# Splitting the MoE combine into one-tile steps spread over more positions of the attention schedule

A Trainium2 kernel in raw Bass, reviewed for correctness before it was run.

## The reference

~~~python
import numpy as np
import jax
import jax.numpy as jnp
def _softmax(x, axis=-1):
    return jax.nn.softmax(x, axis=axis)
def _gelu(x):
    return jax.nn.gelu(x, approximate=True)
def _silu(x):
    return jax.nn.silu(x)
def _sigmoid(x):
    return jax.nn.sigmoid(x)
def _layernorm(x, axis=-1, eps=1e-05):
    m = jnp.mean(x, axis=axis, keepdims=True)
    v = jnp.var(x, axis=axis, keepdims=True)
    return (x - m) / jnp.sqrt(v + eps)
def _scatter_add(tgt, idx, src, axis=0):
    return tgt.at[idx].add(src)
def _segment_sum(src, seg, n):
    return jax.ops.segment_sum(src, seg, n)
kernel_name = 'mk_prb_d1_jaxref_r8_0dc7c0'
def setup_inputs(seed: int=0):
    np.random.seed(seed)
    _w = jnp.asarray
    def _L0_attn_setup():
        import jax, jax.numpy as jnp
        import numpy as np
        HEADS = 16
        DIM_HEAD = 64
        RMS_EPS = 1e-12
        key = jax.random.key(seed)
        k1, k2, k3 = jax.random.split(key, 3)
        b, n, dim = (2, 256, 128)
        dim_inner = HEADS * DIM_HEAD
        x = jax.random.normal(k1, (b, n, dim), dtype=jnp.float32)
        gamma = jnp.ones((dim,), dtype=jnp.float32)
        w_qkv = jax.random.normal(k2, (dim, 3 * dim_inner), dtype=jnp.float32) * dim ** (-0.5)
        w_out = jax.random.normal(k3, (dim_inner, dim), dtype=jnp.float32) * dim_inner ** (-0.5)
        return {'x': x, 'gamma': gamma, 'w_qkv': w_qkv, 'w_out': w_out}
    _L0_attn_in = _L0_attn_setup()
    def _L0_ffn_setup():
        import jax, jax.numpy as jnp
        import numpy as np
        B, S, D, F, E = (2, 256, 128, 512, 8)
        LN_EPS = 1e-05
        def _layer_norm(x, gamma, beta):
            mu = jnp.mean(x, axis=-1, keepdims=True)
            var = jnp.mean(jnp.square(x - mu), axis=-1, keepdims=True)
            return (x - mu) * jax.lax.rsqrt(var + LN_EPS) * gamma + beta
        key = jax.random.key(seed)
        ks = jax.random.split(key, 8)
        def xavier(k, shape):
            fan_in, fan_out = (shape[-1], shape[-2])
            a = jnp.sqrt(6.0 / (fan_in + fan_out))
            return jax.random.uniform(k, shape, jnp.float32, -a, a)
        return {'tgt': jax.random.normal(ks[0], (B, S, D), jnp.float32), 'Wr': xavier(ks[1], (E, D)), 'br': jnp.zeros((E,), jnp.float32), 'W1': xavier(ks[2], (E, F, D)), 'b1': jnp.zeros((E, F), jnp.float32), 'W2': xavier(ks[3], (E, D, F)), 'b2': jnp.zeros((E, D), jnp.float32), 'gamma': jnp.ones((D,), jnp.float32), 'beta': jnp.zeros((D,), jnp.float32)}
    _L0_ffn_in = _L0_ffn_setup()
    _d = {'L0_attn_x': _L0_attn_in['x'], 'L0_attn_gamma': _L0_attn_in['gamma'], 'L0_attn_w_qkv': _L0_attn_in['w_qkv'], 'L0_attn_w_out': _L0_attn_in['w_out'], 'L0_ffn_Wr': _L0_ffn_in['Wr'], 'L0_ffn_br': _L0_ffn_in['br'], 'L0_ffn_W1': _L0_ffn_in['W1'], 'L0_ffn_b1': _L0_ffn_in['b1'], 'L0_ffn_W2': _L0_ffn_in['W2'], 'L0_ffn_b2': _L0_ffn_in['b2'], 'L0_ffn_gamma': _L0_ffn_in['gamma'], 'L0_ffn_beta': _L0_ffn_in['beta']}
    _x0 = _d['L0_attn_x']
    _d['L0_attn_x'] = jax.random.normal(jax.random.fold_in(jax.random.key(seed), 1), (4, 1024, 128), dtype=_x0.dtype)
    del _x0
    return _d
def reference(L0_attn_x, L0_attn_gamma, L0_attn_w_qkv, L0_attn_w_out, L0_ffn_Wr, L0_ffn_br, L0_ffn_W1, L0_ffn_b1, L0_ffn_W2, L0_ffn_b2, L0_ffn_gamma, L0_ffn_beta):
    def _L0_attn_ref(x, gamma, w_qkv, w_out):
        import jax, jax.numpy as jnp
        import numpy as np
        HEADS = 16
        DIM_HEAD = 64
        RMS_EPS = 1e-12
        b, n, dim = x.shape
        h, d = (HEADS, DIM_HEAD)
        l2 = jnp.maximum(jnp.linalg.norm(x, axis=-1, keepdims=True), RMS_EPS)
        normed = x / l2 * dim ** 0.5 * gamma
        qkv = (normed @ w_qkv).reshape(b, n, 3, h, d)
        qkv = jnp.transpose(qkv, (2, 0, 3, 1, 4))
        q, k, v = (qkv[0], qkv[1], qkv[2])
        q = q * d ** (-0.5)
        sim = jnp.einsum('bhid,bhjd->bhij', q, k)
        mask_value = -jnp.finfo(sim.dtype).max
        causal_mask = jnp.triu(jnp.ones((n, n), dtype=bool), k=1)
        sim = jnp.where(causal_mask, mask_value, sim)
        attn = jax.nn.softmax(sim, axis=-1)
        out = jnp.einsum('bhij,bhjd->bhid', attn, v)
        out = jnp.transpose(out, (0, 2, 1, 3)).reshape(b, n, h * d)
        return out @ w_out
    def _L0_ffn_ref(tgt, Wr, br, W1, b1, W2, b2, gamma, beta):
        import jax, jax.numpy as jnp
        import numpy as np
        B, S, D, F, E = (2, 256, 128, 512, 8)
        LN_EPS = 1e-05
        def _layer_norm(x, gamma, beta):
            mu = jnp.mean(x, axis=-1, keepdims=True)
            var = jnp.mean(jnp.square(x - mu), axis=-1, keepdims=True)
            return (x - mu) * jax.lax.rsqrt(var + LN_EPS) * gamma + beta
        logits = jnp.einsum('bsd,ed->bse', tgt, Wr) + br
        top_v, top_i = jax.lax.top_k(logits, 2)
        top_w = jax.nn.softmax(top_v, axis=-1)
        n_exp = logits.shape[-1]
        router_w = jnp.sum(jax.nn.one_hot(top_i, n_exp, dtype=top_w.dtype) * top_w[..., None], axis=-2)
        h = jnp.einsum('bsd,efd->bsef', tgt, W1) + b1
        h = jax.nn.relu(h)
        o = jnp.einsum('bsef,edf->bsed', h, W2) + b2
        tgt2 = jnp.einsum('bsed,bse->bsd', o, router_w)
        return _layer_norm(tgt + tgt2, gamma, beta)
    x = L0_attn_x
    xn = _layernorm(x, axis=-1)
    x = x + _L0_attn_ref(xn, L0_attn_gamma, L0_attn_w_qkv, L0_attn_w_out) + _L0_ffn_ref(xn, L0_ffn_Wr, L0_ffn_br, L0_ffn_W1, L0_ffn_b1, L0_ffn_W2, L0_ffn_b2, L0_ffn_gamma, L0_ffn_beta)
    return x
_drawn_inputs = setup_inputs
def setup_inputs(seed=0):
    import zlib
    import numpy as np
    out = dict(_drawn_inputs(seed))
    spreads = {'L0_attn_gamma': (1.0, 0.2),
     'L0_ffn_br': (0.0, 0.1),
     'L0_ffn_b1': (0.0, 0.1),
     'L0_ffn_b2': (0.0, 0.1),
     'L0_ffn_gamma': (1.0, 0.2),
     'L0_ffn_beta': (0.0, 0.1)}
    factors = {}
    for name, (base, spread) in spreads.items():
        noise = np.random.default_rng([zlib.crc32(name.encode()), seed]).standard_normal(out[name].shape)
        drawn = base * np.exp(spread * noise) if base else spread * noise
        out[name] = jnp.asarray(drawn.astype(out[name].dtype))
    for name, factor in factors.items():
        out[name] = (out[name] * factor).astype(out[name].dtype)
    return out
~~~

## The kernel before

This version passed the check below.

Parts that the change does not touch are left out, as marked.

~~~python
from contextlib import ExitStack
import concourse.bass as bass
from concourse import mybir
ALU = mybir.AluOpType
ACT = mybir.ActivationFunctionType
AX_X = mybir.AxisListType.X
AX_XY = mybir.AxisListType.XY
F32 = mybir.dt.float32
F32R = mybir.dt.float32r
BF16 = mybir.dt.bfloat16
I32 = mybir.dt.int32
U32 = mybir.dt.uint32
P = 128
BANK = 512
LN_EPS = 1e-5
RMS_EPS = 1e-12
TINY = 1e-30
MASKED = -1e30
def attention_and_experts(nc, x, attn_gamma, w_qkv, w_out, w_router, b_router,
                          w1, b1, w2, b2, ffn_gamma, ffn_beta, out):
    BATCH, SEQ, D = x.shape
    EXPERTS, FF, _ = w1.shape
    HEAD = 64
    HEADS = w_out.shape[0] // HEAD
    PAIRS = HEADS // 2
    TILES = SEQ // P
    ALL_TILES = BATCH * TILES
    GROUP = BANK // P
    FT = FF // P
    SCALE = float(HEAD) ** -0.5
# ... lines 31 to 33 left out
    with ExitStack() as whole:
        def sb(ctx, name, shape, dt=F32):
            return ctx.enter_context(nc.sbuf_tensor(name, shape, dt))
        def ps(ctx, name, shape, dt=F32):
            return ctx.enter_context(nc.psum_tensor(name, shape, dt))
        def sem(name):
            return whole.enter_context(nc.semaphore(name))
# ... lines 41 to 55 left out
        REGIONS = 2
        RT = ALL_TILES // REGIONS
        REGION = 2 * RT + EXPERTS - 1
        SORTED = REGIONS * REGION
        sorted_x = nc.dram_tensor("sorted_x", [SORTED * P, D], F32).ap()
        sorted_y = nc.dram_tensor("sorted_y", [SORTED * P, D], F32).ap()
# ... lines 62 to 91 left out
        expert_stored = [sem(f"expert_stored{i}") for i in range(3)]
        waited = sem("waited")
        RESULTS = 3
        RSQRT_STEPS = 11
        def rsqrt_step(dve, n, v, y, t):
            if n == 0:
                return dve.tensor_scalar(t.bitcast(I32), v.bitcast(I32), 1, None, ALU.logical_shift_right)
# ... lines 99 to 104 left out
            return dve.scalar_tensor_tensor(out=y, in0=t, scalar=1.5, in1=y, op0=ALU.add, op1=ALU.mult)
        def qkv_weights(sp, hp):
            src = w_qkv.rearrange("d (s h c) -> d s h c", s=3, c=P)
            sp.dma_start(w_raw[:], src[:, :, bass.ds(hp, 1)].rearrange("d s h c -> d (s h) c")
                         ).then_inc(qkv_loaded, 16)
        def w_hi(act, hp):
            act.wait_ge(qkv_loaded, hp * 16 + 16)
            act.activation(wqk_hi[:], w_raw[:, 0:2], ACT.Copy).then_inc(wqk_hi_done, 1)
        def w_lo(dve, hp):
            dve.wait_ge(wqk_hi_done, hp + 1)
            dve.tensor_tensor(wqk_lo[:], w_raw[:, 0:2], wqk_hi[:].bitcast(F32),
                              ALU.subtract).then_inc(wqk_split, 1)
        with ExitStack() as ph1:
            LOAD = 3
# ... lines 119 to 206 left out
            UNROLL = 2 * LOAD
            FIRST = 3
            LOOPS = (SORTED - FIRST - 1) // UNROLL
            def expert_steps(eng, step):
                for j in range(FIRST):
                    step(j, j, None)
# ... lines 213 to 215 left out
                for j in range(FIRST + LOOPS * UNROLL, SORTED + 3):
                    step(j, j, None)
            def has(j, i, tile):
                return i is not None or 0 <= j + tile < SORTED
            def expert_of(eng, tile):
                return eng.value_load(tile_expert[0:1, bass.ds(tile, 1)], min_val=0, max_val=EXPERTS - 1)
            def times(k, i, ring):
                n = k // ring
                return n if i is None else i * (UNROLL // ring) + n
            with nc.Block() as block:
                @block.sync
                def _(sp):
# ... lines 228 to 237 left out
                    def load(m, slot):
                        sp.wait_ge(rows_turned, m * LOAD + 1)
                        sp.dma_start(rows[:, slot], src[:, bass.ds(m * LOAD, LOAD)]).then_inc(rows_loaded[slot], 16)
                    sp.wait_ge(turned, units.index(("w2", 1)) + 1)
                    loads = REGION // LOAD
# ... lines 243 to 282 left out
                def _(act):
# ... lines 284 to 303 left out
                    def evacuate(u):
# ... lines 305 to 310 left out
                        elif kind == "n":
                            act.activation(nT[:, cols], src[:], ACT.Copy, scale=agamma[:, 0:1])
                            act.activation(nT_hi[:, cols], src[:], ACT.Copy,
                                           scale=agamma[:, 0:1]).then_inc(act_read, 1)
                        elif kind == "wr":
                            act.activation(wrT[:], src[:, 0:EXPERTS], ACT.Copy).then_inc(bank_free[u % 4], 1)
# ... lines 317 to 341 left out
                    exponentials(1)
                    def step(j, k, i):
                        if has(j, i, -1):
                            e = expert_of(act, j - 1)
# ... lines 346 to 364 left out
                    act.wait_ge(set_up, 7)
                    act.sem_inc(waited, 1)
                    expert_steps(act, step)
                @block.vector
                def _(dve):
# ... lines 370 to 405 left out
                    def lower(u):
# ... lines 407 to 411 left out
                        if kind == "w1":
                            dve.tensor_tensor(w1T_lo[:, n], src[:], w1T_hi[:, n].bitcast(F32),
                                              ALU.subtract).then_inc(bank_free[u % 4], 1)
                        else:
                            cols = slice(n * BANK, (n + 1) * BANK)
                            dve.scalar_tensor_tensor(out=nT_lo[:, cols], in0=src[:], scalar=agamma[:, 0:1],
                                                     in1=nT_hi[:, cols].bitcast(F32), op0=ALU.mult,
                                                     op1=ALU.subtract).then_inc(bank_free[u % 4], 1)
                    def router(r):
                        over = [P, RT, EXPERTS]
# ... lines 422 to 438 left out
                        then(dve.tensor_reduce(two[:], prod[:], AX_X, ALU.add))
                        dve.tensor_tensor(gap[:], two[:, 1], two[:, 0], ALU.subtract).then_inc(exp_asked, 1)
                    def places(r):
                        toks = slice(r * RT, (r + 1) * RT)
# ... lines 443 to 463 left out
                        then(dve.tensor_reduce(two_f[:], prod[:], AX_X, ALU.add))
                        dve.tensor_copy(slots[:, :, toks], two_f[:]).then_inc(slots_ready, 1)
                    def experts_and_weights(r):
                        toks = slice(r * RT, (r + 1) * RT)
# ... lines 468 to 500 left out
                    def rows_to_lo(j, k):
                        dve.wait_ge(rows_hi, j + 1)
                        dve.tensor_tensor(rowsT_lo[:, k % 2], turned_rows[k % 2], rowsT_hi[:, k % 2].bitcast(F32),
                                          ALU.subtract).then_inc(rows_split, 1)
                    def step(j, k, i):
                        if has(j, i, -2):
                            e = expert_of(dve, j - 2)
# ... lines 508 to 514 left out
                        if has(j, i, -2):
                            dve.wait_ge(expert_stored[(k - 2) % RESULTS], times(k - 2, i, RESULTS) * 16 + 16)
                            dve.wait_ge(expert_out, j - 1)
                            dve.tensor_tensor(result[:, (k - 2) % RESULTS], obank[k % 2][:],
                                              b2_all[:, bass.ds(e, 1)].rearrange("p e d -> p (e d)"),
                                              ALU.add).then_inc(expert_copied, 1)
                    expert_steps(dve, step)
                @block.tensor
                def _(pe):
                    def turn(u):
# ... lines 525 to 544 left out
                        else:
                            b = n // per_batch
                            pe.wait_ge(xn_ready if kind == "xn" else nrm_ready, b + 1)
                            for q in range(GROUP):
                                t = n * GROUP + q
# ... lines 550 to 589 left out
                    pe.wait_ge(set_up, 7)
                    pe.sem_inc(waited, 1)
                    tile_experts = {}
                    def turn_rows(j, k, i):
# ... lines 594 to 596 left out
                        pe.transpose(turned_rows[k % 2], rows[:, slot, k % LOAD], ident[:]).then_inc(rows_turned, 1)
                    def step(j, k, i):
                        if has(j, i, 0):
                            tile_experts[k] = expert_of(pe, j)
# ... lines 601 to 614 left out
                        if has(j, i, 0):
                            pe.wait_ge(rows_split, j + 1)
                            w_hi = w1T_hi[:, bass.ds(e_in, 1)].rearrange("p e f -> p (e f)")
                            w_lo = w1T_lo[:, bass.ds(e_in, 1)].rearrange("p e f -> p (e f)")
                            pe.matmul(bank[k % 2][:], rowsT_hi[:, k % 2], w_hi, start=True, stop=False)
                            pe.matmul(bank[k % 2][:], rowsT_hi[:, k % 2], w_lo, start=False, stop=False)
                            pe.matmul(bank[k % 2][:], rowsT_lo[:, k % 2], w_hi, start=False,
                                      stop=True).then_inc(hidden_done, 1)
                        if has(j, i, -2):
                            pe.wait_ge(relu_done, j - 1)
                            pe.wait_ge(expert_copied, j - 3 + 4)
                            for f in range(FT):
                                ins = pe.matmul(obank[k % 2][:], hiddenT[:, (k - 2) % 2, f],
                                                w2T[:, bass.ds(e_out, 1), f].rearrange("p e d -> p (e d)"),
                                                start=(f == 0), stop=(f == FT - 1))
                            ins.then_inc(expert_out, 1)
                    expert_steps(pe, step)
        wout_loaded = sem("wout_loaded")
        mask_zeroed = sem("mask_zeroed")
# ... lines 634 to 651 left out
        inv_stored = [sem(f"inv_stored{i}") for i in range(2)]
        scale_spread = [sem(f"scale_spread{i}") for i in range(2)]
        normalised = sem("normalised")
        y_added = sem("y_added")
        stored = sem("stored")
        small2_loaded = sem("small2_loaded")
        group_taken = sem("group_taken")
        gathered = sem("gathered")
        x_again = sem("x_again")
        comb_step = sem("comb_step")
        with ExitStack() as ph2:
            q_a = [[sb(ph2, f"q_a{i}{s}", [P, SEQ], F32R) for s in range(2)] for i in range(2)]
            k_a = [[sb(ph2, f"k_a{i}{s}", [P, SEQ], F32R) for s in range(2)] for i in range(2)]
            q_b = [[sb(ph2, f"q_b{i}{s}", [HEAD + 1, SEQ], F32R) for s in range(2)] for i in range(2)]
            k_b = [[sb(ph2, f"k_b{i}{s}", [HEAD + 1, SEQ], F32R) for s in range(2)] for i in range(2)]
            v_hi = [sb(ph2, f"v_hi{i}", [P, TILES, 2, HEAD + 1], F32R) for i in range(2)]
            v_lo = [sb(ph2, f"v_lo{i}", [P, TILES, 2, HEAD], F32R) for i in range(2)]
            RING = 6
            PROBS = 4
            probs = sb(ph2, "probs", [P, PROBS, BANK])
            p_hi = sb(ph2, "p_hi", [P, RING, BANK], F32R)
            p_lo = sb(ph2, "p_lo", [P, RING, BANK], F32R)
            raw = sb(ph2, "raw", [HEAD + 1, 2, 2, BANK])
            heads = sb(ph2, "heads", [P, SEQ])
            FOLD = 16
            den = sb(ph2, "den", [FOLD, 2, BANK // FOLD])
            inv = sb(ph2, "inv", [FOLD, 2, BANK // FOLD])
            scale = sb(ph2, "scale", [HEAD, 2, BANK])
            inv_rows = nc.dram_tensor("inv_rows", [2, BANK], F32).ap()
            wo = sb(ph2, "wo", [P, D])
            ident16 = sb(ph2, "ident16", [P, P], BF16)
            later = sb(ph2, "later", [P, P], BF16)
            row_max = sb(ph2, "row_max", [P, 2, TILES])
            shift = sb(ph2, "shift", [GROUP, 2, P], F32R)
            fgamma = sb(ph2, "fgamma", [P, D])
            fbeta = sb(ph2, "fbeta", [P, D])
            places = sb(ph2, "places", [P, 2 * GROUP], U32)
            two_y = sb(ph2, "two_y", [P, 2 * GROUP, D])
            x_row = sb(ph2, "x_row", [P, GROUP, D])
            gstat = sb(ph2, "gstat", [P, GROUP, 6])
            gmom = sb(ph2, "gmom", [P, GROUP, 2])
            gvar = sb(ph2, "gvar", [P, 3, GROUP])
            gsc = sb(ph2, "gsc", [P, 4, GROUP])
            max_ps = ps(ph2, "max_ps", [P, 2, BANK])
            score_ps = [ps(ph2, f"score_ps{i}", [P, BANK]) for i in range(2)]
            head_ps = ps(ph2, "head_ps", [P, SEQ])
            misc_ps = [ps(ph2, f"misc_ps{i}", [P, BANK]) for i in range(2)]
            chunks = [(half, j, max(half * BANK, j * P))
                      for half, keys in ((0, (0, 3, 1, 2)), (1, (0, 7, 1, 6, 2, 5, 4, 3))) for j in keys]
            LAST = [3, 11]
            CH = len(chunks)
            DIAG = [q0 == j * P for _, j, q0 in chunks]
            WIDTH = [(half + 1) * BANK - q0 for half, _, q0 in chunks]
            LAG = 4
            CHAIN = [("fold", 5), ("invert", 8), ("store", 9), ("spread", 12), ("normalise", 16)]
            CONSTS = 6
            G = BATCH * 2
            ALL_HEADS = PAIRS * G
            ALL_PAIRS = PAIRS * BATCH
            max_parts = [(0, 0), (1, 1), (2, 0), (3, 1), (7, None), (6, None), (5, None), (4, None)]
            MAX_AT = [0, 1, 2, 3, 4, 6, 8, 10]
            FIRST_WIDE = {0: (4, 5), 1: (6,), 2: (7,)}
            FIRST_MAX_AT = [3, 4, 5, 6, 7, 8, 9, 10]
            PARTS = len(max_parts)
            BEFORE = [-1, -1, 0, 1, 3, 4, 5, 6]
            HALF_MAX = [3, PARTS - 1]
            assert CH % 2 == 0
            PROJECT_AT = [{0: 0, 1: 1, 3: 2, 5: 3}, {1: 4, 5: 5}]
            GATHER_AT = [(1, c) for c in (6, 7, 8, 9, 10, 11)] + [(2, c) for c in (1, 3, 5)]
            COMBINE_AT = [(g, c) for g in (3, 4, 5) for c in (0, 2, 3, 6, 7, 10, 11)][:10 + RSQRT_STEPS]
            COMBINE_STEPS = 11 + RSQRT_STEPS
            Y_AT = {8: 0, CH + 4: 1}
            MISC_KINDS = ("project", "shift", "y")
            TAKEN_LATER = {"project_lo": "project", "add": "y"}
            def beside(at):
                g, c = at // CH, at % CH
                hp, r = g // G, g % G
                order = []
                if g < ALL_HEADS:
                    order.append(("score", g, c))
                if g == 0 and c in FIRST_WIDE:
                    order += [("max", 0, m) for m in FIRST_WIDE[c]]
                max_at = MAX_AT if g else FIRST_MAX_AT
                if g + 1 < ALL_HEADS and c in max_at:
                    order.append(("max", g + 1, max_at.index(c)))
                if c in PROJECT_AT[g % 2] and g // 2 + 1 < ALL_PAIRS:
                    order.append(("project", g // 2 + 1, PROJECT_AT[g % 2][c]))
                    order.append(("project_lo", *order[-1][1:]))
                p, since = (g - 2) // 2, (g % 2) * CH + c
                if 0 <= p < ALL_PAIRS and since in Y_AT:
                    order.append(("y", p, Y_AT[since]))
                    order.append(("add", p, Y_AT[since]))
                if g + 1 < ALL_HEADS and c == (7 if g else 8):
                    order.append(("shift", g + 1, 0))
                if g < ALL_HEADS and c == (1 if g else 2):
                    order.append(("shift", g, 1))
                for kind, lag in CHAIN:
                    if at >= lag and (at - lag) // CH < ALL_HEADS and (at - lag) % CH in LAST:
                        order.append((kind, (at - lag) // CH, LAST.index((at - lag) % CH)))
                if g < ALL_HEADS and (r, c) in GATHER_AT:
                    order.append(("gather", GATHER_AT.index((r, c)), hp))
                if g < ALL_HEADS and (r, c) in COMBINE_AT:
                    order.append(("combine", COMBINE_AT.index((r, c)), hp))
                if r == G - 3 and c == 10 and hp + 1 < PAIRS:
                    order.append(("weights", 0, hp + 1))
                if at >= LAG and (at - LAG) // CH < ALL_HEADS:
                    order.append(("pv", (at - LAG) // CH, (at - LAG) % CH))
                return order
            def numbered(order):
                out_, place, n = [], {}, 0
                for o in order:
                    if o[0] in MISC_KINDS:
                        place[o] = n
                        out_.append((*o, n))
                        n += 1
                    elif o[0] in TAKEN_LATER:
                        out_.append((*o, place[(TAKEN_LATER[o[0]], *o[1:])]))
                    else:
                        out_.append((*o, None))
                return out_
            order = [(kind, 0, n) for n in range(6) for kind in ("project", "project_lo")]
            order += [("max", 0, m) for m in range(HALF_MAX[0] + 1)] + [("shift", 0, 0)]
# ... lines 774 to 777 left out
            def n_max(g, m):
                return g * PARTS + m
            def n_chunk(g, c):
                return g * CH + c
            def n_half(g, half):
                return g * 2 + half
            def n_y(p, n):
                return p * 2 + n
            def results_stored(eng):
                for n in range(RESULTS):
                    eng.wait_ge(expert_stored[n], 16 * (1 + len(range(n, SORTED, RESULTS))))
            with nc.Block() as block:
                @block.sync
                def _(sp):
                    def out_weights(hp):
                        sp.dma_start(wo[:], w_out[bass.ds(hp * P, P), :]).then_inc(wout_loaded, 16)
                    def fold_denominator(g, half):
                        sp.wait_ge(raw_out, n_half(g, half) + 1)
# ... lines 796 to 801 left out
                    def spread_inverse(g, half):
                        sp.wait_ge(inv_stored[half], 16 * g + 16)
                        sp.dma_start(scale[:, half], inv_rows[half].partition_broadcast(HEAD)
                                     ).then_inc(scale_spread[half], 16)
                    def copies(p):
                        i = p % 2
                        sp.wait_ge(hi_done, p * 8 + 8)
                        for s in range(2):
                            k_hi, q_hi = k_a[i][s][0:HEAD, :].bitcast(F32), q_a[i][s][0:HEAD, :].bitcast(F32)
                            sp.dma_start(k_a[i][s][HEAD:P, :].bitcast(F32), k_hi).then_inc(copies_done, 16)
                            sp.dma_start(q_b[i][s][0:HEAD, :].bitcast(F32), q_hi).then_inc(copies_done, 16)
                    sp.dma_start(fgamma[:], ffn_gamma.partition_broadcast(P)).then_inc(small2_loaded, 16)
                    sp.dma_start(fbeta[:], ffn_beta.partition_broadcast(P)).then_inc(small2_loaded, 16)
                    out_weights(0)
                    def lay_shift(g, half):
# ... lines 817 to 820 left out
                    for kind, g, c, u in order:
# ... lines 822 to 828 left out
                        elif kind == "gather" and g == 0:
                            sp.wait_ge(group_taken, c + 1)
                            if c == 0:
                                results_stored(sp)
                            sp.dma_start(x_row[:], x_tiles[:, c * GROUP:(c + 1) * GROUP]).then_inc(x_again, 16)
                        elif kind == "fold":
                            fold_denominator(g, c)
# ... lines 836 to 839 left out
                        elif kind == "y" and c == 1 and g % BATCH == BATCH - 1 and g + 1 < ALL_PAIRS:
                            sp.wait_ge(misc_ready, u + 1)
                            out_weights(g // BATCH + 1)
                    sp.wait_ge(comb_step, PAIRS * COMBINE_STEPS)
                    for p in range(BATCH):
                        sp.wait_ge(y_added, n_y((PAIRS - 1) * BATCH + p, 1) + 3)
# ... lines 846 to 849 left out
                def _(pool):
# ... lines 851 to 864 left out
                    for kind, g, c, _ in order:
                        if kind == "gather" and g:
                            n = g - 1
                            pool.wait_ge(group_taken, c + 1)
                            if c == 0 and n == 0:
                                results_stored(pool)
                            pool.sem_inc(waited, 1)
                            pool.indirect_dma_start(
                                two_y[:, n], None, sorted_y,
                                bass.IndirectOffsetOnAxis(ap=places[:, n:n + 1], axis=0)).then_inc(gathered, 16)
                        if kind == "score":
                            slot = n_chunk(g, c) % RING
                            pool.wait_ge(probs_ready, n_chunk(g, c) + 1 + 2)
                            w = WIDTH[c]
                            pool.tensor_tensor(p_lo[:, slot, 0:w], probs[:, n_chunk(g, c) % PROBS, 0:w],
                                               p_hi[:, slot, 0:w].bitcast(F32),
                                               ALU.subtract).then_inc(p_split, 1)
                @block.scalar
                def _(act):
                    act.sem_inc(probs_ready, 2)
                    def project(p, n, u):
                        i = p % 2
                        act.wait_ge(misc_ready, u + 1)
                        src = misc_ps[u % 2]
                        if n < 4:
                            dst, cols = (q_a, k_a)[n // 2][i], slice(n % 2 * BANK, (n % 2 + 1) * BANK)
                            for s in range(2):
                                act.activation(dst[s][0:HEAD, cols], src[s * HEAD:(s + 1) * HEAD, :],
                                               ACT.Copy).then_inc(hi_done, 1)
                        else:
                            t = (n - 4) * GROUP
                            act.activation(v_hi[i][:, t:t + GROUP, :, 0:HEAD],
                                           src[:].rearrange("p (t s c) -> p t s c", s=2, c=HEAD),
                                           ACT.Copy).then_inc(v_hi_done, 1)
                    def shifts(g, half, u):
                        act.wait_ge(misc_ready, u + 1)
                        act.activation(shift[:, half], misc_ps[u % 2][0:GROUP, 0:P], ACT.Copy,
                                       scale=-1.0).then_inc(shift_turned, 1)
                    for kind, g, c, u in order:
                        if kind == "score":
# ... lines 905 to 909 left out
                            for p, ring in ((probs, PROBS), (p_hi, RING)):
                                ins = act.activation(p[:, n_chunk(g, c) % ring, 0:width],
                                                     score_ps[n_chunk(g, c) % 2][:, 0:width], ACT.Exp,
                                                     scale=SCALE)
                            ins.then_inc(probs_ready, 1)
                        elif kind == "project":
                            project(g, c, u)
                        elif kind == "weights":
                            w_hi(act, c)
                        elif kind == "shift":
                            shifts(g, c, u)
                        elif kind == "pv" and c in LAST:
                            half = LAST.index(c)
                            cols = slice(half * BANK, (half + 1) * BANK)
                            act.wait_ge(pv_done, n_chunk(g, c) + 1 + RING)
                            if g >= 2:
                                act.wait_ge(normalised, n_half(g - 2, half) + 1)
                            act.activation(raw[:, g % 2, half], head_ps[0:HEAD + 1, cols],
                                           ACT.Copy).then_inc(raw_out, 1)
                @block.vector
                def _(dve):
                    def project(p, n, u):
                        i = p % 2
                        if n >= 4:
                            t = (n - 4) * GROUP
                            dve.wait_ge(v_hi_done, p * 2 + (n - 3))
                            dve.tensor_tensor(v_lo[i][:, t:t + GROUP],
                                              misc_ps[u % 2][:].rearrange("p (t s c) -> p t s c", s=2, c=HEAD),
                                              v_hi[i][:, t:t + GROUP, :, 0:HEAD].bitcast(F32),
                                              ALU.subtract).then_inc(v_done, 1)
                            return
                        cols = slice(n % 2 * BANK, (n % 2 + 1) * BANK)
                        src = misc_ps[u % 2]
                        for s in range(2):
                            dve.wait_ge(hi_done, p * 8 + (n * 2 + s + 1))
                            hi = (q_a, k_a)[n // 2][i][s][0:HEAD, cols].bitcast(F32)
                            lo = q_a[i][s][HEAD:P, cols] if n < 2 else k_b[i][s][0:HEAD, cols]
                            ins = dve.tensor_tensor(lo, src[s * HEAD:(s + 1) * HEAD, :], hi, ALU.subtract)
                        ins.then_inc(lo_done, 1)
                    def maximum(g, m):
                        t, bank = max_parts[m]
                        dve.wait_ge(max_scores, n_max(g, m) + 1)
                        if bank is None:
                            src, axes = max_ps[:, :, 0:(t + 1) * P // 2], AX_XY
                        else:
                            src, axes = max_ps[:, bank, 0:(t + 1) * P], AX_X
                        dve.tensor_reduce(row_max[:, g % 2, t:t + 1], src, axes, ALU.max).then_inc(max_taken, 1)
                    def combine(hp, part):
                        toks, over = bass.ds(hp * GROUP, GROUP), [P, GROUP, D]
                        if part == 0:
                            dve.wait_ge(small2_loaded, 32)
                            dve.wait_ge(x_again, hp * 16 + 16)
                            dve.tensor_copy(gsc[:, 0], mean[:, toks])
                            dve.tensor_copy(gsc[:, 1], rstd[:, toks])
                            dve.tensor_copy(gsc[:, 2:4], weights[:, :, toks]).then_inc(comb_step, 1)
                            return
                        dve.wait_ge(comb_step, hp * COMBINE_STEPS + part)
                        if part == 1:
                            for q in range(GROUP):
                                ins = dve.tensor_scalar(x_row[:, q], x_row[:, q], gsc[:, 0, q:q + 1],
                                                        gsc[:, 1, q:q + 1], ALU.subtract, ALU.mult)
                        elif part in (2, 3):
                            if part == 2:
                                dve.wait_ge(gathered, hp * (16 * 2 * GROUP) + 16 * 2 * GROUP)
                            for q in range(GROUP):
                                ins = dve.scalar_tensor_tensor(out=x_row[:, q], in0=two_y[:, (part - 2) * GROUP + q],
                                                               scalar=gsc[:, part, q:q + 1], in1=x_row[:, q],
                                                               op0=ALU.mult, op1=ALU.add)
                        elif part == 4:
                            for q in range(GROUP):
                                ins = dve.bn_stats(gstat[:, q], x_row[:, q])
                        elif part == 5:
                            dve.sem_inc(waited, 1)
                            for q in range(GROUP):
                                ins = dve.bn_aggr(gmom[:, q], gstat[:, q])
                        elif part == 6:
                            ins = dve.tensor_scalar(gvar[:, 0], gmom[:, :, 1], LN_EPS, None, ALU.add)
                        elif part < 7 + RSQRT_STEPS:
                            ins = rsqrt_step(dve, part - 7, gvar[:, 0], gvar[:, 1], gvar[:, 2])
                        elif part == 7 + RSQRT_STEPS:
                            for q in range(GROUP):
                                ins = dve.tensor_scalar(x_row[:, q], x_row[:, q], gmom[:, q, 0:1],
                                                        gvar[:, 1, q:q + 1], ALU.subtract, ALU.mult)
                        elif part == 8 + RSQRT_STEPS:
                            ins = dve.tensor_tensor(x_row[:], x_row[:], fgamma[:].unsqueeze(1).broadcast_to(over),
                                                    ALU.mult)
                        else:
                            dve.tensor_tensor(x_row[:], x_row[:], fbeta[:].unsqueeze(1).broadcast_to(over),
                                              ALU.add).then_inc(comb_step, 1)
                            dve.wait_ge(comb_step, hp * COMBINE_STEPS + (part + 1))
                            ins = dve.tensor_tensor(acc[:, toks], acc[:, toks], x_row[:], ALU.add)
                        ins.then_inc(comb_step, 1)
                    def invert(g, half):
                        dve.wait_ge(den_folded[half], 16 * g + 16)
                        dve.reciprocal(inv[:, half], den[:, half]).then_inc(inverted, 1)
                    def normalise(g, half):
                        cols = slice(half * BANK, (half + 1) * BANK)
                        s = g % 2
                        dve.wait_ge(scale_spread[half], 16 * g + 16)
                        dve.tensor_tensor(heads[s * HEAD:(s + 1) * HEAD, cols], raw[0:HEAD, s, half], scale[:, half],
                                          ALU.mult).then_inc(normalised, 1)
                    def add_y(p, n, u):
                        tile0 = p % BATCH * TILES + n * GROUP
                        toks = slice(tile0, tile0 + GROUP)
                        dve.wait_ge(misc_ready, u + 1)
                        dve.tensor_tensor(acc[:, toks], misc_ps[u % 2][:].rearrange("p (t d) -> p t d", t=GROUP),
                                          acc[:, toks], ALU.add).then_inc(y_added, 1)
                    dve.sem_inc(pv_done, RING)
                    dve.sem_inc(y_added, 2)
                    for kind, g, c, u in order:
                        if kind == "max":
                            maximum(g, c)
                        elif kind == "project_lo":
                            project(g, c, u)
                        elif kind == "weights":
                            w_lo(dve, c)
                        elif kind == "invert":
                            invert(g, c)
                        elif kind == "normalise":
                            normalise(g, c)
                        elif kind == "add":
                            add_y(g, c, u)
                        elif kind == "gather" and g == 0:
                            dve.tensor_copy(places[:].rearrange("p (n q) -> p n q", n=2),
                                            slots[:, :, c * GROUP:(c + 1) * GROUP]).then_inc(group_taken, 1)
                        elif kind == "combine":
                            combine(c, g)
                @block.tensor
                def _(pe):
                    def misc_read(kind, g, n):
                        if kind == "project" and n < 4:
                            pe.wait_ge(lo_done, g * 4 + (n + 1))
                        elif kind == "project":
                            pe.wait_ge(v_done, g * 2 + (n - 3))
                        elif kind == "shift":
                            pe.wait_ge(shift_turned, n_half(g, n) + 1)
                        else:
                            pe.wait_ge(y_added, n_y(g, n) + 3)
                    def misc_bank(u):
                        if u >= 2:
                            misc_read(*misc_units[u - 2])
                        return misc_ps[u % 2]
                    def project(p, n, u):
                        toks = (p % BATCH) * SEQ
                        dst = misc_bank(u)
                        if n < 4:
                            w = n // 2
                            cols = slice(toks + n % 2 * BANK, toks + (n % 2 + 1) * BANK)
                            if n == 0 and p % BATCH == 0:
                                pe.wait_ge(wqk_split, p // BATCH + 1)
                            pe.matmul(dst[:], wqk_hi[:, w], nT_hi[:, cols], start=True, stop=False)
                            pe.matmul(dst[:], wqk_hi[:, w], nT_lo[:, cols], start=False, stop=False)
                            ins = pe.matmul(dst[:], wqk_lo[:, w], nT_hi[:, cols], start=False, stop=True)
                        else:
                            for q in range(GROUP):
                                t0 = toks + ((n - 4) * GROUP + q) * P
                                ins = pe.matmul(dst[:, q * P:(q + 1) * P], nT[:, t0:t0 + P], w_raw[:, 2],
                                                start=True, stop=True)
                        ins.then_inc(misc_ready, 1)
                    def max_scores_of(g, m):
# ... lines 1070 to 1080 left out
                        rows = q_a[i][s][:, t * P:(t + 1) * P]
                        for b in (0, 1) if bank is None else (bank,):
                            w = (t + 1) * P // 2 if bank is None else (t + 1) * P
                            k0 = b * w if bank is None else 0
# ... lines 1085 to 1149 left out
_INS = ['L0_attn_x', 'L0_attn_gamma', 'L0_attn_w_qkv', 'L0_attn_w_out', 'L0_ffn_Wr', 'L0_ffn_br', 'L0_ffn_W1',
        'L0_ffn_b1', 'L0_ffn_W2', 'L0_ffn_b2', 'L0_ffn_gamma', 'L0_ffn_beta']
_OUTS = [((4, 1024, 128), 'float32')]
def kernel(**inputs):
# ... lines 1154 to 1159 left out
    for name in _INS:
        a = _np.ascontiguousarray(inputs[name])
        arrays[f"in_{name}_dram"] = a
        args.append(nc.dram_tensor(f"in_{name}_dram", a.shape, _mybir.dt.from_np(a.dtype), kind="ExternalInput").ap())
    for i, (shape, dtype) in enumerate(_OUTS):
        dt = _mybir.dt.from_np(_np.dtype(dtype))
        args.append(nc.dram_tensor(f"out_{i}_dram", shape, dt, kind="ExternalOutput").ap())
# ... lines 1167 to 1171 left out
~~~

## The change

The combine stage normalises x, adds the two gathered expert rows, applies the final layer norm and adds the result to `acc`. It is cut from 21 scheduled parts into 36 short steps, listed by name in `COMBINE` and placed one per slot over heads 3 to 7 of each group of eight. Shorter Vector steps should delay the attention work on the same engine less. The per-token scalars are now read straight from `mean`, `rstd` and `weights`, so the staging tile `gsc` and its copies go away.

~~~diff
--- before.py
+++ after.py
@@ -690,9 +690,8 @@
             x_row = sb(ph2, "x_row", [P, GROUP, D])
             gstat = sb(ph2, "gstat", [P, GROUP, 6])
             gmom = sb(ph2, "gmom", [P, GROUP, 2])
             gvar = sb(ph2, "gvar", [P, 3, GROUP])
-            gsc = sb(ph2, "gsc", [P, 4, GROUP])
             max_ps = ps(ph2, "max_ps", [P, 2, BANK])
             score_ps = [ps(ph2, f"score_ps{i}", [P, BANK]) for i in range(2)]
             head_ps = ps(ph2, "head_ps", [P, SEQ])
             misc_ps = [ps(ph2, f"misc_ps{i}", [P, BANK]) for i in range(2)]
@@ -717,10 +716,14 @@
             HALF_MAX = [3, PARTS - 1]
             assert CH % 2 == 0
             PROJECT_AT = [{0: 0, 1: 1, 3: 2, 5: 3}, {1: 4, 5: 5}]
             GATHER_AT = [(1, c) for c in (6, 7, 8, 9, 10, 11)] + [(2, c) for c in (1, 3, 5)]
-            COMBINE_AT = [(g, c) for g in (3, 4, 5) for c in (0, 2, 3, 6, 7, 10, 11)][:10 + RSQRT_STEPS]
-            COMBINE_STEPS = 11 + RSQRT_STEPS
+            COMBINE = ([("centre", q) for q in range(GROUP)] + [("first", q) for q in range(GROUP)]
+                       + [("second", q) for q in range(GROUP)] + [("stats", q) for q in range(GROUP)]
+                       + [("moments", 0), ("variance", 0)] + [("rsqrt", n) for n in range(RSQRT_STEPS)]
+                       + [("scale", q) for q in range(GROUP)] + [("gamma", 0), ("beta", 0), ("sum", 0)])
+            COMBINE_STEPS = len(COMBINE)
+            COMBINE_AT = [(g, c) for g in (3, 4, 5, 6, 7) for c in (0, 1, 2, 3, 5, 7, 9, 11)][:COMBINE_STEPS]
             Y_AT = {8: 0, CH + 4: 1}
             MISC_KINDS = ("project", "shift", "y")
             TAKEN_LATER = {"project_lo": "project", "add": "y"}
             def beside(at):
@@ -954,50 +957,44 @@
                         else:
                             src, axes = max_ps[:, bank, 0:(t + 1) * P], AX_X
                         dve.tensor_reduce(row_max[:, g % 2, t:t + 1], src, axes, ALU.max).then_inc(max_taken, 1)
                     def combine(hp, part):
-                        toks, over = bass.ds(hp * GROUP, GROUP), [P, GROUP, D]
+                        step, q = COMBINE[part]
+                        tile, one = hp * GROUP + q % GROUP, x_row[:, q % GROUP]
                         if part == 0:
                             dve.wait_ge(small2_loaded, 32)
                             dve.wait_ge(x_again, hp * 16 + 16)
-                            dve.tensor_copy(gsc[:, 0], mean[:, toks])
-                            dve.tensor_copy(gsc[:, 1], rstd[:, toks])
-                            dve.tensor_copy(gsc[:, 2:4], weights[:, :, toks]).then_inc(comb_step, 1)
-                            return
                         dve.wait_ge(comb_step, hp * COMBINE_STEPS + part)
-                        if part == 1:
-                            for q in range(GROUP):
-                                ins = dve.tensor_scalar(x_row[:, q], x_row[:, q], gsc[:, 0, q:q + 1],
-                                                        gsc[:, 1, q:q + 1], ALU.subtract, ALU.mult)
-                        elif part in (2, 3):
-                            if part == 2:
+                        if step == "centre":
+                            ins = dve.tensor_scalar(one, one, mean[:, tile:tile + 1], rstd[:, tile:tile + 1],
+                                                    ALU.subtract, ALU.mult)
+                        elif step in ("first", "second"):
+                            n = 1 if step == "second" else 0
+                            if n == 0 and q == 0:
                                 dve.wait_ge(gathered, hp * (16 * 2 * GROUP) + 16 * 2 * GROUP)
-                            for q in range(GROUP):
-                                ins = dve.scalar_tensor_tensor(out=x_row[:, q], in0=two_y[:, (part - 2) * GROUP + q],
-                                                               scalar=gsc[:, part, q:q + 1], in1=x_row[:, q],
-                                                               op0=ALU.mult, op1=ALU.add)
-                        elif part == 4:
-                            for q in range(GROUP):
-                                ins = dve.bn_stats(gstat[:, q], x_row[:, q])
-                        elif part == 5:
-                            dve.sem_inc(waited, 1)
+                            ins = dve.scalar_tensor_tensor(out=one, in0=two_y[:, n * GROUP + q],
+                                                           scalar=weights[:, n, tile:tile + 1], in1=one,
+                                                           op0=ALU.mult, op1=ALU.add)
+                        elif step == "stats":
+                            ins = dve.bn_stats(gstat[:, q], one)
+                        elif step == "moments":
                             for q in range(GROUP):
                                 ins = dve.bn_aggr(gmom[:, q], gstat[:, q])
-                        elif part == 6:
+                        elif step == "variance":
                             ins = dve.tensor_scalar(gvar[:, 0], gmom[:, :, 1], LN_EPS, None, ALU.add)
-                        elif part < 7 + RSQRT_STEPS:
-                            ins = rsqrt_step(dve, part - 7, gvar[:, 0], gvar[:, 1], gvar[:, 2])
-                        elif part == 7 + RSQRT_STEPS:
-                            for q in range(GROUP):
-                                ins = dve.tensor_scalar(x_row[:, q], x_row[:, q], gmom[:, q, 0:1],
-                                                        gvar[:, 1, q:q + 1], ALU.subtract, ALU.mult)
-                        elif part == 8 + RSQRT_STEPS:
-                            ins = dve.tensor_tensor(x_row[:], x_row[:], fgamma[:].unsqueeze(1).broadcast_to(over),
-                                                    ALU.mult)
+                        elif step == "rsqrt":
+                            ins = rsqrt_step(dve, q, gvar[:, 0], gvar[:, 1], gvar[:, 2])
+                        elif step == "scale":
+                            ins = dve.tensor_scalar(one, one, gmom[:, q, 0:1], gvar[:, 1, q:q + 1],
+                                                    ALU.subtract, ALU.mult)
+                        elif step == "gamma":
+                            ins = dve.tensor_tensor(x_row[:], x_row[:], fgamma[:].unsqueeze(1).broadcast_to(
+                                [P, GROUP, D]), ALU.mult)
+                        elif step == "beta":
+                            ins = dve.tensor_tensor(x_row[:], x_row[:], fbeta[:].unsqueeze(1).broadcast_to(
+                                [P, GROUP, D]), ALU.add)
                         else:
-                            dve.tensor_tensor(x_row[:], x_row[:], fbeta[:].unsqueeze(1).broadcast_to(over),
-                                              ALU.add).then_inc(comb_step, 1)
-                            dve.wait_ge(comb_step, hp * COMBINE_STEPS + (part + 1))
+                            toks = slice(hp * GROUP, (hp + 1) * GROUP)
                             ins = dve.tensor_tensor(acc[:, toks], acc[:, toks], x_row[:], ALU.add)
                         ins.then_inc(comb_step, 1)
                     def invert(g, half):
                         dve.wait_ge(den_folded[half], 16 * g + 16)
~~~

## The check

The check is the build for the chip, then a run in the instruction-level simulator with its race detector on. The run must end, and the outputs must be finite and agree with the reference within bounds. The ways it can end:

A. it passes
B. a data race: two accesses to the same memory (SBUF, PSUM or DRAM) that nothing orders, a PSUM bank conflict among them
C. a semaphore race: a wait that different increments can meet, or an increment or clear that is not ordered with a wait and can change what the wait sees
D. deadlock or hang: instructions wait on each other for ever, whether the build finds the cycle, the simulator stops, or the run times out
E. NaN or inf turns up in an output or on the way
F. wrong values: finite, but they differ from the reference by more than the check allows
G. a read of memory that was never written or still holds another tile's data, or an access out of bounds
H. the build refuses the kernel: no space, an operand or instruction that the hardware rules do not allow, or a check of the builder such as low-precision accumulation
I. the chip stops the program with an error

## The review, before the run

**Step counts.** `COMBINE` holds 4+4+4+4 tile steps, 2 for moments and variance, 11 rsqrt, 4 scale and 3 final, which is 36. `COMBINE_AT` has 5×8 = 40 slots cut to 36, so the last step, `("sum", 0)`, sits at (r=7, c=3). Each step ends in one `ins.then_inc(comb_step, 1)`. Each waits for `hp * COMBINE_STEPS + part`. SP's final wait is 8×36 = 288, which is reached. No cycle appears, because combine waits only on earlier loads, gathers and its own steps.

**Steps within combine.** Every read of `x_row`, `gstat`, `gmom` or `gvar` follows a `comb_step` wait covering the previous step. The four `bn_aggr` share one increment on the last, the same in-order completion the old parts relied on. Safe.

**x_row, two_y, places.** The next load and gathers wait for `group_taken`, raised by a Vector copy at (1,6) of the next group, after `sum` in Vector order. `places` is rewritten only after the `gathered` wait. Eight gathers of 16 give 128, matching `16 * 2 * GROUP`. Safe.

**Scalars.** `mean[:, tile:tile + 1]` and `weights[:, n, tile:tile + 1]` are [P,1] slices of the arrays that the old code copied into `gsc`. `tile` runs 0 to 31. The arithmetic is unchanged, and rsqrt still runs steps 0 to 10.

**acc.** Two Vector paths update it in place: `sum` on tiles `hp*4..hp*4+3`, and `add_y` on `tile0 = p % BATCH * TILES + n * GROUP`. `add_y` waits only for `misc_ready, u + 1`, never for `comb_step`. Formerly `sum` ran at (5,11) and the next add came at (6,8). The `max_taken`/`max_scores` round trips through TensorE in between ordered the two.

Now `sum` runs at (7,3) and an add falls at (7,4), since `Y_AT` has `CH + 4: 1`. Take hp=5, g=47:
- At (47,3), `sum` writes `acc[:, 20:24]`.
- At (47,4), p = (47−2)//2 = 22, p%4 = 2 and n = 1, so tile0 = 16+4 = 20. `add_y` reads and writes `acc[:, 20:24]`.

Vector's sequence there is maximum(48,3), normalise(45,1), sum, maximum(48,4), add_y. The waits after `sum` do not appear to cover it:
- maximum(48,4) waits for scores whose bank, by `BEFORE[4] = 3`, needs maximum(48,3). That is before `sum`.
- y(22,1) needs the normalised heads 44 and 45. The last, normalise(45,1), lands at 45·12+11+16 = (47,3). `beside` emits CHAIN before combine, so it too is before `sum`.
- Its misc bank was last used two units back, by project(24,4) at (47,1). That is also before `sum`.

So nothing shown carries `sum`'s completion back to Vector before `add_y` reads the tiles. Only program order on one engine remains. The Trainium skill's VectorE page says the drain between Vector instructions does not make a same-engine read-after-write safe and that a semaphore does. It also reports that one intervening op hid the effect in measurement, and maximum(48,4) does intervene. The kernel itself waits on `comb_step` between every dependent pair, such as beta and sum, which suggests the detector demands such an edge. The simulated value would probably still be right. This is the least trusted place.

The reverse order is safe: the add at (46,8) is followed by combine steps whose `comb_step` waits cover it before `sum`. Other groups do not collide, because the add at (7,4) always takes tiles 20–23 and only hp=5 owns those.

**Dropped `dve.sem_inc(waited, 1)`.** The old code put it between the wait and `bn_aggr`. Similar spacers stand before indirect DMAs and expert-index loads. If the builder folds a wait into the next instruction and `bn_aggr` cannot carry it, the build would refuse. The visible code gives no proof, so this is second.

**Space.** Removing `gsc` only frees SBUF. PSUM is untouched.

Chances: A 0.23, B 0.56, C 0.02, D 0.02, E 0.01, F 0.03, G 0.01, H 0.11, I 0.01.

Forecast: B

## The result

The version failed with a data race.

~~~text
RaceCondition: Single-core race (core 0)
READ(acc) without proper synchronization with prior op WRITE(acc) which is DVE instruction #1566, but this READ is only synchronized with DVE instructions through #1565.
Prior Instruction I-13186 : DVE TensorTensor wait:S[comb_step]>=215 out=[dt.float32@acc_set+2560:[[4096, 128], [1, 512]]] in=[dt.float32@acc_set+2560:[[4096, 128], [1, 512]], dt.float32@x_row_set:[[512, 128], [1, 512]]] op=AluOpType.add  update:S[comb_step]++1
Current Instruction I-13190 : DVE TensorTensor wait:S[misc_ready]>=291 out=[dt.float32@acc_set+2560:[[4096, 128], [1, 512]]] in=[dt.float32@misc_ps0_set:[[512, 128], [1, 512]], dt.float32@acc_set+2560:[[4096, 128], [1, 512]]] op=AluOpType.add  update:S[y_added]++1
~~~

## The repair

A later version passed the same check. Against the failing version:

~~~diff
--- before.py
+++ after.py
@@ -951,18 +951,19 @@
                         ins.then_inc(lo_done, 1)
                     def maximum(g, m):
                         t, bank = max_parts[m]
                         dve.wait_ge(max_scores, n_max(g, m) + 1)
                         if bank is None:
                             src, axes = max_ps[:, :, 0:(t + 1) * P // 2], AX_XY
                         else:
                             src, axes = max_ps[:, bank, 0:(t + 1) * P], AX_X
                         dve.tensor_reduce(row_max[:, g % 2, t:t + 1], src, axes, ALU.max).then_inc(max_taken, 1)
+                    summed = [0]
                     def combine(hp, part):
                         step, q = COMBINE[part]
                         tile, one = hp * GROUP + q % GROUP, x_row[:, q % GROUP]
                         if part == 0:
                             dve.wait_ge(small2_loaded, 32)
                             dve.wait_ge(x_again, hp * 16 + 16)
                         dve.wait_ge(comb_step, hp * COMBINE_STEPS + part)
                         if step == "centre":
                             ins = dve.tensor_scalar(one, one, mean[:, tile:tile + 1], rstd[:, tile:tile + 1],
@@ -989,32 +990,35 @@
                         elif step == "gamma":
                             ins = dve.tensor_tensor(x_row[:], x_row[:], fgamma[:].unsqueeze(1).broadcast_to(
                                 [P, GROUP, D]), ALU.mult)
                         elif step == "beta":
                             ins = dve.tensor_tensor(x_row[:], x_row[:], fbeta[:].unsqueeze(1).broadcast_to(
                                 [P, GROUP, D]), ALU.add)
                         else:
                             toks = slice(hp * GROUP, (hp + 1) * GROUP)
                             ins = dve.tensor_tensor(acc[:, toks], acc[:, toks], x_row[:], ALU.add)
+                            summed[0] = hp + 1
                         ins.then_inc(comb_step, 1)
                     def invert(g, half):
                         dve.wait_ge(den_folded[half], 16 * g + 16)
                         dve.reciprocal(inv[:, half], den[:, half]).then_inc(inverted, 1)
                     def normalise(g, half):
                         cols = slice(half * BANK, (half + 1) * BANK)
                         s = g % 2
                         dve.wait_ge(scale_spread[half], 16 * g + 16)
                         dve.tensor_tensor(heads[s * HEAD:(s + 1) * HEAD, cols], raw[0:HEAD, s, half], scale[:, half],
                                           ALU.mult).then_inc(normalised, 1)
                     def add_y(p, n, u):
                         tile0 = p % BATCH * TILES + n * GROUP
                         toks = slice(tile0, tile0 + GROUP)
                         dve.wait_ge(misc_ready, u + 1)
+                        if summed[0]:
+                            dve.wait_ge(comb_step, summed[0] * COMBINE_STEPS)
                         dve.tensor_tensor(acc[:, toks], misc_ps[u % 2][:].rearrange("p (t d) -> p t d", t=GROUP),
                                           acc[:, toks], ALU.add).then_inc(y_added, 1)
                     dve.sem_inc(pv_done, RING)
                     dve.sem_inc(y_added, 2)
                     for kind, g, c, u in order:
                         if kind == "max":
                             maximum(g, c)
                         elif kind == "project_lo":
                             project(g, c, u)
~~~

## Which parts matter

Each of these was run through the same check:

- only the part of the repair at lines 960 to 960 (from `def combine(hp, part):`) of the failing version: failed with a data race, as before
- the repair without its part at lines 998 to 998 (from `ins.then_inc(comb_step, 1)`) of the failing version: failed with a data race, as before
- the repair without its part at lines 1012 to 1012 (from `dve.tensor_tensor(acc[:, toks], misc_ps[u % 2][:].rearrange("p (t d) -`) of the failing version: failed with a data race, as before

## Why

The change splits combine into 36 steps, so `COMBINE_AT` now takes the first 36 of 40 slots. The last step, `("sum", 0)`, moves from position (5, 11) to position (7, 3) of each group of eight heads. That step runs `dve.tensor_tensor(acc[:, toks], acc[:, toks], x_row[:], ALU.add)`. The other updater of `acc` is `add_y`, whose only wait is `dve.wait_ge(misc_ready, u + 1)`. It never looks at `comb_step`.

The message can be decoded from the code.

- The prior instruction waits for `S[comb_step]>=215`. Since 215 = 5×36 + 35, it is part 35 (`sum`) of hp=5.
- Its offset, `acc_set+2560`, is 20×128, so it covers tiles 20 to 23. These are `slice(hp * GROUP, (hp + 1) * GROUP)` for hp=5.
- hp=5 at (7, 3) is g=47, c=3. One position later, at g=47, c=4, `since` is 12+4 = 16 and `Y_AT` gives n=1. With p = (47−2)//2 = 22 and p % 4 = 2, `tile0` is 16+4 = 20, so the same tiles are read and written.

Vector's order there is maximum(48, 3), normalise(45, 1), sum, maximum(48, 4), add_y. The add depends on y(22, 1), which needs normalised heads whose last piece is normalise(45, 1). That piece is issued just before `sum`. So `misc_ready` proves Vector finished up to the instruction before `sum`, and not `sum` itself. This fits the words "only synchronized with DVE instructions through #1565" against a write that is #1566. The matmul code for y is among the lines left out, so naming #1565 as normalise(45, 1) rests on the schedule and is not printed by the tool.

For an add directly after a sum in this way, only hp=5 collides. The add at (7, 4) always takes tiles 20 to 23, because p = 4·hp + 2 for every hp. In the version before, hp=5's sum came at (45, 11), well ahead of the add at (47, 4), and the check passed. The old ordering was a by-product of distance in the schedule.

The repair records at emission time which sum has been placed in Vector's stream, with `summed[0] = hp + 1`. It then makes the add wait with `dve.wait_ge(comb_step, summed[0] * COMBINE_STEPS)`. For the reported pair this is 6×36 = 216, the value that only the completion of hp=5's sum brings about. That is a real completion edge, so it cures the race and does not merely silence the check. It cannot block for ever, because the sum stands earlier in the same stream and its increments are already in order.

The parts that were run agree. `summed = [0]` alone still races, since nothing reads it. Without `summed[0] = hp + 1` the guard `if summed[0]:` stays false and no wait is emitted, and the race returns. Without the two lines in `add_y` there is no wait either, and the race returns. All three pieces make up one edge.

The removal of `gsc`, the direct reads of `mean`, `rstd` and `weights` and the dropped `dve.sem_inc(waited, 1)` are not the fault. The per-tile splitting matters through the step count, which pushes `sum` to (7, 3). The repair leaves all of them in place and passes. Moving the sum back to an earlier slot might also restore the order; this is not run. The evidence does not say what values the failing version would have produced.

## On a chip

Harm on a chip is possible but not shown. The Trainium skill's VectorE page says that Vector instructions in sequence do not by themselves make a same-engine read-after-write safe, and it measured stale reads when the two were consecutive. It also found that one intervening Vector instruction removed the effect, and by the schedule maximum(48, 4) lies between the sum and the add, so the kernel may come out right by luck of spacing.

## The review in hindsight

The review forecast B and named the exact pair: `sum` of hp=5 at (47,3) and the add of p=22, n=1 at (47,4), both on tiles 20–23. The deciding step was to compute `tile0` for the add that follows the new position. It then followed each wait after `sum` back to the last Vector instruction it proves complete, and found normalise(45,1), one instruction too early. The tool's #1565 against #1566 fits that.

There are two small flaws. For the reverse order the review cites "the add at (46,8)", but that add (p=22, n=0) touches tiles 16 to 19, which are not hp=5's. The closest pair of that kind is the add at (38,8) followed by hp=4's sum at (39,3). The later combine waits on `comb_step` order that pair too, so the conclusion stands. It also gave H 0.11 for the dropped `dve.sem_inc(waited, 1)`; the kernel built and reached the simulator, and the repair passes without that line.

## What to carry to other kernels

When a change moves a step to another place in a static schedule, list every other instruction that touches the same buffer, even on the same engine, and recompute indices around the new place. For each wait between the two, find the last instruction whose completion it proves; a chain that ends one instruction before the write proves nothing about the write. Where two paths on the Vector engine update one accumulator, check in both directions that the later update follows a wait or an explicit drain that proves the earlier update complete, and check it again when the schedule moves.
